# Final batch's tail: third early output projection, hidden layer split by token columns and evacuated on ScalarE, interleaved last FFN2 group, direct PSUM softmax division

A Trainium2 kernel in raw Bass for eight cores, reviewed for correctness before it was run.

## The reference

~~~python
import numpy as np
import jax
import jax.numpy as jnp
def _softmax(x, axis=-1):
    return jax.nn.softmax(x, axis=axis)
def _gelu(x):
    return jax.nn.gelu(x, approximate=True)
def _silu(x):
    return jax.nn.silu(x)
def _sigmoid(x):
    return jax.nn.sigmoid(x)
def _layernorm(x, axis=-1, eps=1e-5):
    m = jnp.mean(x, axis=axis, keepdims=True)
    v = jnp.var(x, axis=axis, keepdims=True)
    return (x - m) / jnp.sqrt(v + eps)
def _scatter_add(tgt, idx, src, axis=0):
    return tgt.at[idx].add(src)
def _segment_sum(src, seg, n):
    return jax.ops.segment_sum(src, seg, n)
kernel_name = 'mk_seq_postln_d1_jaxref_1024_fc5a3f'
def setup_inputs(seed: int = 0):
    np.random.seed(seed)
    _w = jnp.asarray
    def _L0_attn_setup():
        import jax, jax.numpy as jnp
        import numpy as np
        NUM_HEADS = 16
        key = jax.random.key(seed)
        ks = jax.random.split(key, 9)
        B, L, D = (8, 1024, 1024)
        H, dk, dv = (NUM_HEADS, 64, 64)
        s = 0.02
        return {'x': jax.random.normal(ks[0], (B, L, D), dtype=jnp.float32), 'Wq': jax.random.normal(ks[1], (D, H * dk), dtype=jnp.float32) * s, 'bq': jax.random.normal(ks[2], (H * dk,), dtype=jnp.float32) * s, 'Wk': jax.random.normal(ks[3], (D, H * dk), dtype=jnp.float32) * s, 'bk': jax.random.normal(ks[4], (H * dk,), dtype=jnp.float32) * s, 'Wv': jax.random.normal(ks[5], (D, H * dv), dtype=jnp.float32) * s, 'bv': jax.random.normal(ks[6], (H * dv,), dtype=jnp.float32) * s, 'Wo': jax.random.normal(ks[7], (H * dv, D), dtype=jnp.float32) * s, 'bo': jax.random.normal(ks[8], (D,), dtype=jnp.float32) * s}
    _L0_attn_in = _L0_attn_setup()
    def _L0_ffn_setup():
        import jax, jax.numpy as jnp
        import numpy as np
        EPS = 1e-05
        def _quantize(W):
            gamma = jnp.mean(jnp.abs(W))
            return jnp.clip(jnp.round(W / (gamma + EPS)), -1.0, 1.0)
        key = jax.random.key(seed)
        k_x, k_w1, k_b1, k_w2, k_b2 = jax.random.split(key, 5)
        n_embd = 1024
        d_ff = 4 * n_embd
        B, S = (4, 4096)
        bound1 = 1.0 / np.sqrt(n_embd)
        bound2 = 1.0 / np.sqrt(d_ff)
        x = jax.random.normal(k_x, (B, S, n_embd), dtype=jnp.float32)
        W1 = jax.random.uniform(k_w1, (d_ff, n_embd), jnp.float32, -bound1, bound1)
        b1 = jax.random.uniform(k_b1, (d_ff,), jnp.float32, -bound1, bound1)
        W2 = jax.random.uniform(k_w2, (n_embd, d_ff), jnp.float32, -bound2, bound2)
        b2 = jax.random.uniform(k_b2, (n_embd,), jnp.float32, -bound2, bound2)
        return {'x': x, 'W1': W1, 'b1': b1, 'W2': W2, 'b2': b2}
    _L0_ffn_in = _L0_ffn_setup()
    _d = {
        "L0_attn_x": _L0_attn_in["x"],
        "L0_attn_Wq": _L0_attn_in["Wq"],
        "L0_attn_bq": _L0_attn_in["bq"],
        "L0_attn_Wk": _L0_attn_in["Wk"],
        "L0_attn_bk": _L0_attn_in["bk"],
        "L0_attn_Wv": _L0_attn_in["Wv"],
        "L0_attn_bv": _L0_attn_in["bv"],
        "L0_attn_Wo": _L0_attn_in["Wo"],
        "L0_attn_bo": _L0_attn_in["bo"],
        "L0_ffn_W1": _L0_ffn_in["W1"],
        "L0_ffn_b1": _L0_ffn_in["b1"],
        "L0_ffn_W2": _L0_ffn_in["W2"],
        "L0_ffn_b2": _L0_ffn_in["b2"],
    }
    _x0 = _d["L0_attn_x"]
    _d["L0_attn_x"] = jax.random.normal(jax.random.fold_in(jax.random.key(seed), 1), (2, 8192, 1024), dtype=_x0.dtype)
    del _x0
    return _d
def reference(L0_attn_x, L0_attn_Wq, L0_attn_bq, L0_attn_Wk, L0_attn_bk, L0_attn_Wv, L0_attn_bv, L0_attn_Wo, L0_attn_bo, L0_ffn_W1, L0_ffn_b1, L0_ffn_W2, L0_ffn_b2):
    def _L0_attn_ref(x, Wq, bq, Wk, bk, Wv, bv, Wo, bo):
        import jax, jax.numpy as jnp
        import numpy as np
        NUM_HEADS = 16
        B, L, D = x.shape
        H = NUM_HEADS
        scale = 1.0 / jnp.sqrt(jnp.asarray(D, jnp.float32))
        Q = (x @ Wq + bq) * scale
        K = (x @ Wk + bk) * scale
        V = x @ Wv + bv
        dk = Q.shape[-1] // H
        dv = V.shape[-1] // H
        Qr = jnp.transpose(Q.reshape(B * H, dk, L), (0, 2, 1))
        Kr = K.reshape(B * H, dk, L)
        w = jnp.matmul(Qr, Kr)
        w = jax.nn.softmax(w.astype(jnp.float32), axis=-1).astype(w.dtype)
        Vr = jnp.transpose(V.reshape(B * H, dv, L), (0, 2, 1))
        a = jnp.matmul(w, Vr).reshape(B, L, D)
        return a @ Wo + bo
    def _L0_ffn_ref(x, W1, b1, W2, b2):
        import jax, jax.numpy as jnp
        import numpy as np
        EPS = 1e-05
        def _quantize(W):
            gamma = jnp.mean(jnp.abs(W))
            return jnp.clip(jnp.round(W / (gamma + EPS)), -1.0, 1.0)
        Wq1 = _quantize(W1)
        Wq2 = _quantize(W2)
        h = jax.nn.relu(jnp.einsum('bsd,fd->bsf', x, Wq1) + b1)
        out = jnp.einsum('bsf,df->bsd', h, Wq2) + b2
        return out
    x = L0_attn_x
    x = _layernorm(x + _L0_attn_ref(x, L0_attn_Wq, L0_attn_bq, L0_attn_Wk, L0_attn_bk, L0_attn_Wv, L0_attn_bv, L0_attn_Wo, L0_attn_bo), axis=-1)
    x = _layernorm(x + _L0_ffn_ref(x, L0_ffn_W1, L0_ffn_b1, L0_ffn_W2, L0_ffn_b2), axis=-1)
    return x
~~~

## The kernel before

This version passed the check below.

Parts that the change does not touch are left out, as marked.

~~~python
import numpy as np
import concourse.bass as bass
import concourse.mybir as mybir
from concourse.bass_utils import run_bass_kernel_spmd
from contextlib import ExitStack
F32 = mybir.dt.float32
BF16 = mybir.dt.bfloat16
AF = mybir.ActivationFunctionType
ALU = mybir.AluOpType
AX = mybir.AxisListType
AP = bass.AP
NB = 4
NP = 8
STEPS = 64
HSTEPS = NP * STEPS
TOTAL = NB * HSTEPS
DRAIN = 3
PTR = 12
QR = 3
WR = 6
CR = 3
OR = 4
THR_LAG = 30
O_AT = 28
SOFT_SCALE = float(2.0 ** -10)
LN_EPS = 1e-5
QN = 4096 * 1024
RECS = 8
X_LAG = 30
NORM_LAG = 3
EARLY = 2
LN_GAP = 13
RATE = 3.22
EXP_SLOTS = 4.2
PAUSE = 8
def slots_of(group):
    return 64 if group[0] == "f2" else 16
def ffn_groups(h, first=0):
    return ([("o", h, t) for t in range(first, 4)] + [("f1", h, i) for i in range(16)]
            + [("f2", h, i) for i in range(4)])
PRO = ([("k", 0, m) for m in range(4)] + [("q", 0, 0)] + [("v", 0, f) for f in range(4)])
ATT = ([("q", 0, m) for m in range(1, 4)] + [("k", h, m) for h in range(1, 4) for m in range(4)]
       + [("v", h, f) for h in range(1, 4) for f in range(4)]
       + [("q", h, m) for h in range(1, 4) for m in range(4)]
       + [g for h in range(3) for g in ffn_groups(h)] + [("o", NB - 1, t) for t in range(EARLY)])
TAIL = ffn_groups(NB - 1, EARLY)
GROUPS = PRO + ATT + TAIL
GIDX = {g: i for i, g in enumerate(GROUPS)}
NPRO, NATT = len(PRO), len(PRO) + len(ATT)
UNITS = [(p, g, (b + i) % 2, odd) for p in range(NB * NP) for b in range(16) for i in range(2)
         for g in (2 * b, 2 * b + 1) for odd in range(2)]
def value_count(p, g):
    return 64 * p + 4 * (g // 2) + 3 + g % 2
def is_switch(group, k):
    return k % 8 == 4 if group[0] == "f2" else k == 8
def plan():
    due, after = [0.0] * len(UNITS), TOTAL + 2.0
    for u in reversed(range(len(UNITS))):
        p, g, _, _ = UNITS[u]
        due[u] = min(STEPS * p + 2 * g + PTR - 2 + 0.67, after)
# ... lines 61 to 66 left out
    for s in range(TOTAL + DRAIN):
# ... lines 68 to 109 left out
        rows.append(row)
    assert u == len(UNITS) and G == NATT, (u, G, k)
    return rows, at, sums
SLOTS, FILL_AT, SUMS_AT = plan()
ENDS = {FILL_AT[G][-1]: G for G in range(NPRO, NATT)}
SUMS_TAKEN = {s: p for p, s in SUMS_AT.items()}
def bank(G):
    if G < NPRO:
        return G % 3, G - 3
    if G < NATT:
        return 0, (G - 1 if G > NPRO else 6)
    i = G - NATT
    return i % 3, (G - 3 if i >= 3 else G - 1 if i == 0 else -1)
def side_plan():
    ends, taken = set(ENDS), set(SUMS_AT.values())
    norm, prep = {}, {}
    def is_free(s, long):
        near = (s - 1, s, s + 1, s + 2) if long else (s - 1, s, s + 1)
        return not (s in norm or any(n in ends or n in taken for n in near))
    for p in range(NB * NP - 1):
        s = SUMS_AT[p] + 2
        for k in range(RECS + 2):
            while not is_free(s, False):
                s += 1
            norm[s] = (p, k)
            s += 1
    s = 6
    for i in range(128):
        while not is_free(s, i >= 64) or i >= 64 and s + 1 in norm:
            s += 1
        prep[s] = i
        s += 4 if i < 64 else 5
    return norm, prep
NORM, PREP = side_plan()
NORMED = {p: s for s, (p, k) in NORM.items() if k == RECS + 1}
assert all(NORMED[NP * h + 2 * t + 1] < FILL_AT[GIDX["o", h, t]][0] for _, h, t in ATT if _ == "o")
THR_AT = {s: i // 32 for s, i in PREP.items() if i in (31, 63)}
QUANT_AT = {i - 64: s for s, i in PREP.items() if i >= 64}
def chunk_group(c):
    h, i = c // 48, c % 48
    if i < 16:
        return GIDX["f1", h, i], True
    return GIDX["f2", h, (i - 16) // 8], (i - 16) % 8 == 7
def chunk_inc(c):
    return sum(1 for k in range(c + 1) if not chunk_group(k)[1])
CHUNK_INC = [chunk_inc(c) for c in range(48 * NB)]
def chunk_use(c, last):
    at, i = FILL_AT[chunk_group(c)[0]], c % 48
    return at[15 * last] if i < 16 else at[(i - 16) % 8 * 8 + 7 * last]
assert all(QUANT_AT[2 * c + 1] + 10 < chunk_use(c, 0) for c in range(32))
STAGED = [g for g in PRO + ATT if g[0] == "q" or (g[0] in "kv" and g[1] >= 1)]
SIDX = {g: i for i, g in enumerate(STAGED)}
def staged_count(n, ring):
    return sum(32 if STAGED[k][0] == "q" else 16 for k in range(n + 1) if k % ring == n % ring)
SR = 3
KV_AT = 26
def build_nc():
    nc = bass.Bass("TRN2", target_bir_lowering=False)
    def dram(name, shape, dtype=F32, kind="ExternalInput"):
        return nc.dram_tensor(name, shape, dtype, kind=kind)
    xh = dram("x", [2048, 1024])
    xth = dram("xT", [NB, 128, 4096])
    wh = {k: dram(n, [128, 8192]) for k, n in (("q", "Wq"), ("k", "Wk"), ("v", "Wv"), ("o", "Wo"))}
    bqh, bkh, boh, b2h = (dram(n, [1024]) for n in ("bq", "bk", "bo", "b2"))
# ... lines 174 to 189 left out
    K = alloc("K", [128, 4096], BF16)
    V = alloc("V", [128, 8192], BF16)
    Q = alloc("Q", [128, QR * 1024], BF16)
    PT = alloc("PT", [128, PTR * 1024], BF16)
# ... lines 194 to 217 left out
    W = {"k": alloc("Wk_sb", [128, 8192], BF16), "v": alloc("Wv_sb", [128, 8192], BF16)}
# ... lines 219 to 231 left out
    with ExitStack() as es:
        E = es.enter_context
        psS = E(nc.psum_tensor("psS", [128, 2048], F32))
        psO = E(nc.psum_tensor("psO", [128, 1024], F32))
        psF = E(nc.psum_tensor("psF", [128, 1024], F32))
        def sem(name):
            return E(nc.semaphore(name))
        sW = {k: sem(f"sW{k}") for k in "kqvo"}
        sXT = [sem(f"sXT{i}") for i in range(3)]
        sBias, sBias2 = sem("sBias"), sem("sBias2")
        sStg = [sem(f"sStg{i}") for i in range(SR)]
        sQ = [sem(f"sQ{i}") for i in range(QR)]
        sK = [sem(f"sK{i}") for i in range(4)]
        sV = [sem(f"sV{i}") for i in range(4)]
        sRing = [sem(f"sRing{i}") for i in range(WR)]
        sWch = [sem(f"sWch{i}") for i in range(CR)]
        sQw = [sem(f"sQw{i}") for i in range(OR)]
        sGs, sGr = sem("sGs"), sem("sGr")
        sX1 = [sem(f"sX1{i}") for i in range(4)]
        sY = [sem(f"sY{i}") for i in range(4)]
        sX1T = [sem(f"sX1T{i}") for i in range(2)]
        pS, pV, pF, pW, pX = sem("pS"), sem("pV"), sem("pF"), sem("pW"), sem("pX")
        aExp = sem("aExp")
        vInit, vEv, vO, vRec, vMul = sem("vInit"), sem("vEv"), sem("vO"), sem("vRec"), sem("vMul")
        vPrep, vGacc, vX1bf, vLn1, vY = sem("vPrep"), sem("vGacc"), sem("vX1bf"), sem("vLn1"), sem("vY")
        vMv, vSt, vOwn = sem("vMv"), sem("vSt"), sem("vOwn")
        gInit, gBo, gB2, gVar, gRstd = sem("gInit"), sem("gBo"), sem("gB2"), sem("gVar"), sem("gRstd")
        blk = E(nc.Block())
        def out_banks(G):
            i = bank(G)[0]
            if i == 0:
                return psF[:, 0:512], psF[:, 512:1024]
# ... lines 264 to 266 left out
        def _(e):
# ... lines 268 to 279 left out
            def load_x1(h, t):
                if h > 0:
                    e.wait_ge(sY[t], 16 * h)
                e.dma_start(x1[:, t * 1024:t * 1024 + 1024],
                            AP(xh, (h * 512 + t * 128) * 1024, [[1024, 128], [1, 1024]])).then_inc(sX1[t], 16)
            def add_bo(h, t):
                e.wait_ge(sX1[t], 16 * (h + 1))
                e.tensor_tensor(x1[:, t * 1024:t * 1024 + 1024], x1[:, t * 1024:t * 1024 + 1024],
                                bo_bc[:, :], ALU.add).then_inc(gBo, 1)
            def add_b2(h, t):
                e.wait_ge(vLn1, 4 * h + t + 1)
                e.tensor_tensor(x1[:, t * 1024:t * 1024 + 1024], x1[:, t * 1024:t * 1024 + 1024],
                                b2_bc[:, :], ALU.add).then_inc(gB2, 1)
            def inverse_std(t, n):
                inverse[0] += 1
                e.wait_ge(vMv, inverse[0])
                if inverse[0] > 1:
                    e.wait_ge(gRstd, inverse[0] - 1)
                e.tensor_scalar(vareps[:, 0:n], AP(mv, 2 * t + 1, [[8, 128], [2, n]]), LN_EPS, None, ALU.add
                                ).then_inc(gVar, 1)
                e.wait_ge(gVar, inverse[0])
                e.tensor_tensor(rstd[:, t:t + n], vareps[:, 0:n], mhalf[:, 0:n], ALU.pow).then_inc(gRstd, 1)
            inverse = [0]
            e.wait_ge(gInit, 1)
            e.wait_ge(sBias2, 2 * 16)
            for s in range(TOTAL):
# ... lines 306 to 309 left out
                if s in ENDS:
                    kind, h, i = GROUPS[ENDS[s]]
                    if (kind, h, i) == ("q", 0, 3):
                        e.wait_ge(pF, ENDS[s] + 1)
                        load_xt(3)
                    if kind == "v" and 4 * (h - 1) + i < 8:
                        m = 4 * (h - 1) + i
                        if m == 0:
                            e.wait_ge(pF, GIDX["k", 3, 3] + 1)
                        e.dma_start(Wo[:, m * 1024:m * 1024 + 1024],
                                    AP(wh["o"], m * 1024, [[8192, 128], [1, 1024]])).then_inc(sW["o"], 16)
                    if kind == "q" and h == 1:
                        load_x1(0, i)
                    if kind == "q" and h == 2:
                        add_bo(0, i)
                    if kind == "o":
                        add_b2(h, i)
                    if kind == "f2" and i % 2 == 1:
                        load_x1(h + 1, i - 1)
                        load_x1(h + 1, i)
                        add_bo(h + 1, i - 1)
                        add_bo(h + 1, i)
            for t in range(EARLY, 4):
                inverse_std(t, 1)
                add_b2(NB - 1, t)
            inverse_std(0, 2)
            inverse_std(2, 2)
        @blk.sync
        def _(e):
            e.dma_start(bk_bc[:, :], AP(bkh, 0, [[0, 128], [1, 1024]])).then_inc(sBias, 16)
            e.dma_start(bq_bc[:, :], AP(bqh, 0, [[0, 128], [1, 1024]])).then_inc(sBias, 16)
            e.dma_start(bvc[:, :], bvh.ap()[:, :]).then_inc(sBias, 16)
            e.dma_start(b1c[:, :], b1h.ap()[:, :]).then_inc(sBias, 16)
            def store_stage(G):
                kind, h, m = GROUPS[G]
                e.wait_ge(vEv, 2 * G + 2)
                n = SIDX[kind, h, m]
                at = (n % SR) * 1024
                if kind == "v":
                    e.dma_start(AP(vsh, h * 524288 + m * 1024, [[4096, 128], [1, 1024]]),
                                stg[:, at:at + 1024]).then_inc(sStg[n % SR], 16)
                    return
# ... lines 352 to 355 left out
                for par in range(2):
                    e.dma_start(AP(qsh, h * 524288 + (2 * m + par) * 1024, [[8192, 64], [1, 1024]]),
                                stg[64 * par:64 * par + 64, at:at + 1024]).then_inc(sStg[n % SR], 16)
            def load_q(p):
                h, j = p // NP, p % NP
# ... lines 361 to 364 left out
                for par in range(2):
                    e.dma_start(Q[64 * par:64 * par + 64, (p % QR) * 1024:(p % QR) * 1024 + 1024],
                                AP(qsh, h * 524288 + j * 1024, [[8192, 64], [1, 1024]])).then_inc(sQ[p % QR], 16)
            def load_kv(h, m):
                p = NP * h - 1
# ... lines 370 to 374 left out
                e.wait_ge(pS, STEPS * p + 16 * m + 16)
                e.dma_start(K[:, m * 1024:m * 1024 + 1024],
                            AP(ksh, h * 524288 + m * 1024, [[4096, 128], [1, 1024]])).then_inc(sK[m], 16)
                e.wait_ge(pV, value_count(p, 8 * m + 7))
                for j in (2 * m, 2 * m + 1):
                    e.dma_start(AP(V, j * 1024, [[8192, 128], [128, 8], [1, 64]]),
                                AP(vsh, h * 524288 + j * 64, [[4096, 128], [512, 8], [1, 64]])).then_inc(sV[m], 16)
            def load_chunk(c):
                if c >= WR:
                    G, ends = chunk_group(c - WR)
                    if ends:
                        e.wait_ge(pF, G + 1)
                    else:
                        e.wait_ge(pW, CHUNK_INC[c - WR])
                else:
                    e.wait_ge(pF, GIDX["q", 3, 3] + 1)
                i = c % 48
                if i < 16:
                    e.dma_start(ring[c % WR][:, :], AP(wq1h, i * 262144, [[2048, 128], [1, 2048]])
                                ).then_inc(sRing[c % WR], 16)
                else:
                    e.dma_start(ring[c % WR][:, :], AP(wq2h, (i % 16) * 262144, [[2048, 128], [1, 2048]])
                                ).then_inc(sRing[c % WR], 16)
            def prep_load(i):
                if i >= CR:
                    e.wait_ge(vPrep, i - CR + 1)
                src = w1h if i % 64 < 32 else w2h
                e.dma_start(Wch[:, (i % CR) * 1024:(i % CR) * 1024 + 1024],
                            AP(src, (i % 32 // 2) * 262144 + (i % 2) * 1024, [[2048, 128], [1, 1024]])
                            ).then_inc(sWch[i % CR], 16)
            def prep_store(i):
                e.wait_ge(vPrep, i + 1)
                dst = wq1h if i % 64 < 32 else wq2h
                e.dma_start(AP(dst, (i % 32 // 2) * 262144 + (i % 2) * 1024, [[2048, 128], [1, 1024]]),
                            qout[:, (i % OR) * 1024:(i % OR) * 1024 + 1024]).then_inc(sQw[i % OR], 16)
            def store_sum(w):
                e.wait_ge(vGacc, w + 1)
                e.dma_start(AP(gscrh, 128 * w, [[1, 128], [1, 1]]), gacc[:, w:w + 1]).then_inc(sGs, 16)
            def load_sum(w):
                e.wait_ge(sGs, 16 * (w + 1))
                e.dma_start(grow[:, :], AP(gscrh, 128 * w, [[0, 128], [1, 128]])).then_inc(sGr, 16)
            def transpose_x1(h, t):
                e.wait_ge(vX1bf, 4 * h + t + 1)
                e.dma_start_transpose(AP(x1T, t * 128, [[4096, 128], [512, 8], [1, 128]]),
                                      x1bf[t % 2][:, :]).then_inc(sX1T[t % 2], 16)
            def store_y(h, t):
                e.wait_ge(vY, 4 * h + t + 1)
                e.dma_start(AP(yh, (h * 512 + t * 128) * 1024, [[1024, 128], [1, 1024]]),
                            x1[:, t * 1024:t * 1024 + 1024]).then_inc(sY[t], 16)
            store_stage(GIDX["q", 0, 0])
            load_q(0)
            load_q(1)
            e.wait_ge(pS, 1)
            e.dma_start(bo_bc[:, :], AP(boh, 0, [[0, 128], [1, 1024]])).then_inc(sBias2, 16)
            e.dma_start(b2_bc[:, :], AP(b2h, 0, [[0, 128], [1, 1024]])).then_inc(sBias2, 16)
            for i in range(CR):
                prep_load(i)
            chunk = 0
            for s in range(TOTAL):
                if s in ENDS:
                    G = ENDS[s]
# ... lines 436 to 450 left out
                    store_sum(THR_AT[s])
                if s - THR_LAG // 2 in THR_AT:
                    load_sum(THR_AT[s - THR_LAG // 2])
                if s % STEPS == 20 and 2 <= s // STEPS + 1 < NB * NP:
                    load_q(s // STEPS + 1)
                if (s - KV_AT) % 16 == 0 and KV_AT <= (s + STEPS) % HSTEPS < KV_AT + STEPS:
                    h = (s + STEPS) // HSTEPS
                    if 1 <= h < NB:
                        load_kv(h, ((s + STEPS) % HSTEPS - KV_AT) // 16)
                while chunk < 48 * NB:
                    if chunk >= WR:
                        G, ends = chunk_group(chunk - WR)
                        if G >= NATT:
                            break
                        last = chunk_use(chunk - WR, 1)
                    else:
                        last = ENDS_OF["q", 3, 3]
                    if max(last, QUANT_AT[2 * chunk + 1] if chunk < 32 else 0) > s:
                        break
                    for n in (2 * chunk, 2 * chunk + 1) if chunk < 32 else ():
                        e.wait_ge(sQw[n % OR], 16 * (n // OR + 1))
                    load_chunk(chunk)
                    chunk += 1
            for t in range(EARLY, 4):
                transpose_x1(NB - 1, t)
            while chunk < 48 * NB:
                load_chunk(chunk)
                chunk += 1
            for t in range(4):
                store_y(NB - 1, t)
            for t in range(4):
                e.wait_ge(sY[t], 16 * NB)
        @blk.tensor
        def _(e):
            def group_wait(G, second):
                prev = bank(G)[1]
                if prev >= 0:
                    e.wait_ge(vEv, 2 * prev + 1 + second)
            def proj_operands(G, tile, kc, lo, hi):
                kind, h, i = GROUPS[G]
                w, x = W[kind], xT[h % 3]
                if kind == "v":
                    at = kc * 1024 + (2 * i + tile) * 128
                    return w[lo:hi, at:at + 128], x[lo:hi, kc * 512:kc * 512 + 512]
                at = kc * 1024 + tile * 512
                return x[lo:hi, kc * 512 + i * 128:kc * 512 + i * 128 + 128], w[lo:hi, at:at + 512]
            def out_operands(G, tile, m, lo, hi):
                t, at = GROUPS[G][2], m * 1024 + tile * 512
                return A2[lo:hi, m * 512 + t * 128:m * 512 + t * 128 + 128], Wo[lo:hi, at:at + 512]
            def ffn1_operands(G, tile, kc, lo, hi):
                _, h, i = GROUPS[G]
                at = tile * 1024 + kc * 128
                return ring[(48 * h + i) % WR][lo:hi, at:at + 128], x1T[lo:hi, kc * 512:kc * 512 + 512]
            def ffn2_operands(G, tile, oc, lo, hi):
                _, h, i = GROUPS[G]
                c = 48 * h + 16 + 8 * i + oc // 4
                at = oc * 512 + (i // 2 * 2 + tile) * 128
                return hT[lo:hi, at:at + 128], ring[c % WR][lo:hi, (oc % 4) * 512:(oc % 4) * 512 + 512]
            OPERANDS = {"k": proj_operands, "q": proj_operands, "v": proj_operands, "o": out_operands,
                        "f1": ffn1_operands, "f2": ffn2_operands}
            def group_inputs(G):
                kind, h, i = GROUPS[G]
                if kind in "kqv" and (i == 0 or G == NPRO):
                    e.wait_ge(sXT[h % 3], 16 * (h // 3 + 1))
                    e.wait_ge(sW[kind], 16)
                if kind == "o":
                    if i == 0:
                        e.wait_ge(sW["o"], 16 * 8)
                    e.wait_ge(vMul, 2 * (NP * h + 2 * i + 2))
                if kind == "f1":
                    if i == 0:
                        e.wait_ge(sX1T[0], 32 * (h + 1))
                        e.wait_ge(sX1T[1], 32 * (h + 1))
                    c = 48 * h + i
                    e.wait_ge(sRing[c % WR], 16 * (c // WR + 1))
                if kind == "f2" and i == 0:
                    e.wait_ge(vEv, 2 * G)
            def chunk_input(G, oc):
                _, h, i = GROUPS[G]
                c = 48 * h + 16 + 8 * i + oc // 4
                e.wait_ge(sRing[c % WR], 16 * (c // WR + 1))
            switches = [0]
            def filler_slots(G):
                kind = GROUPS[G][0]
                n = slots_of(GROUPS[G])
                X, Y = out_banks(G)
                def one(tile, kc, upper, out):
                    lo = 64 * upper
                    st, mv_ = OPERANDS[kind](G, tile, kc, lo, lo + 64)
                    first = k == 0
                    return e.matmul(out, st, mv_, start=first, stop=(k == n - 1), tile_position=(lo, 0))
                group_inputs(G)
                for k in range(n):
                    if kind == "f2":
                        c, u = k // 8, k % 8
                        kc, side = 4 * c + u % 4, (u // 4 + c) % 2
# ... lines 547 to 550 left out
                    if side == 0:
                        if k == 0:
                            group_wait(G, 0)
                        mm = one(0, kc, 0, X)
                        if k == 0:
                            group_wait(G, 1)
                        last = one(1, kc, 1, Y)
                    else:
                        mm = one(0, kc, 1, X)
                        last = one(1, kc, 0, Y)
                    if is_switch(GROUPS[G], k):
                        mm._wait_ge(pX, switches[0])
                    if k == n - 1:
                        last.then_inc(pF, 1)
                    elif is_switch(GROUPS[G], k + 1):
                        switches[0] += 1
                        last.then_inc(pX, 1)
                    elif kind == "f2" and k % 8 == 7:
                        last.then_inc(pW, 1)
                    yield
            def whole_group(G):
                kind = GROUPS[G][0]
                n = slots_of(GROUPS[G]) // 2
                X, Y = out_banks(G)
                group_inputs(G)
                for kc in range(n):
                    if kind == "f2" and kc % 4 == 0:
                        chunk_input(G, kc)
                    for tile, out in enumerate((X, Y)):
                        if kc == 0:
                            group_wait(G, tile)
                        st, mv_ = OPERANDS[kind](G, tile, kc, 0, 128)
                        mm = e.matmul(out, st, mv_, start=(kc == 0), stop=(kc == n - 1))
                    if kc == n - 1:
                        mm.then_inc(pF, 1)
                    elif kind == "f2" and kc % 4 == 3:
                        mm.then_inc(pW, 1)
            def filler():
                for G in range(NPRO, NATT):
                    yield from filler_slots(G)
            def scores(s):
                p, r = s // STEPS, s % STEPS
                h, g, half = p // NP, r // 2, r % 2
                if r == 0:
                    e.wait_ge(sQ[p % QR], 32 * (p // QR + 1))
                if p % NP == 0 and h >= 1 and r % 16 == 0:
                    e.wait_ge(sK[r // 16], 16 * h)
                if s == 0:
                    e.wait_ge(vEv, 2 * NPRO)
                at, q = (s % 2) * 1024, (p % QR) * 1024 + half * 512
                mm = e.matmul(psS[:, at:at + 512], K[0:64, g * 128:g * 128 + 128], Q[0:64, q:q + 512],
                              start=True, stop=True, tile_position=(0, 0))
                if s >= 2:
                    mm._wait_ge(aExp, s - 1)
                e.matmul(psS[:, at + 512:at + 1024], K[64:128, g * 128:g * 128 + 128], Q[64:128, q:q + 512],
                         start=True, stop=True, tile_position=(64, 0)).then_inc(pS, 1)
            side_now, done_units = [0], [0]
            def values(s, p, g, side, odd):
                h, m, fb, first = p // NP, g // 8, g % 8, side == g // 2 % 2
                if g == 0 and first and odd == 0 and p >= 1:
                    e.wait_ge(vO, p)
                if p % NP == 0 and h >= 1 and fb == 0 and first and odd == 0:
                    e.wait_ge(sV[m], 32 * h)
                if s >= TOTAL:
                    e.wait_ge(aExp, STEPS * p + 2 * g + 2)
                v = ((2 * m + odd) * 8 + fb) * 128
                def one(half, upper):
                    lo, at = 64 * upper, ((STEPS * p + 2 * g + half) % PTR) * 1024 + odd * 512
                    return e.matmul(psO[:, half * 512:half * 512 + 512], V[lo:lo + 64, v:v + 128],
# ... lines 620 to 622 left out
                if side != side_now[0]:
                    mm._wait_ge(pV, done_units[0])
                    side_now[0] = side
                last = one(1, 1 - side)
                if odd == 1:
                    last.then_inc(pV, 1)
                    done_units[0] += 1
            for G in range(NPRO):
                whole_group(G)
            fill = filler()
            for s in range(TOTAL + DRAIN):
                if s < TOTAL:
                    scores(s)
                for slot in SLOTS[s]:
                    if slot in FILL_AT:
                        next(fill)
                    else:
                        values(s, *slot)
            for _ in fill:
                pass
            for G in range(NATT, len(GROUPS)):
                whole_group(G)
        @blk.scalar
        def _(e):
            e.wait_ge(vInit, 1)
            e.activation(warm[0:1, 8:16], warm[0:1, 0:8], AF.Exp)
            for s in range(TOTAL):
                if s >= PTR and s % 2 == 0:
                    e.wait_ge(pV, value_count((s - PTR) // STEPS, (s - PTR) % STEPS // 2))
                e.activation(PT[:, (s % PTR) * 1024:(s % PTR) * 1024 + 1024],
                             psS[:, (s % 2) * 1024:(s % 2) * 1024 + 1024], AF.Exp, scale=SOFT_SCALE
                             )._wait_ge(pS, s + 1).then_inc(aExp, 1)
        @blk.vector
        def _(e):
            own = [0]
            def done(ins):
                own[0] += 1
                ins.then_inc(vOwn, 1)
                e.wait_ge(vOwn, own[0])
            e.memset(warm[0:1, 0:8], 0.0).then_inc(vInit, 1)
            e.memset(AP(V, 64, [[8192, 128], [128, 64], [1, 64]]), 1.0)
            def evacuate(G):
                kind, h, i = GROUPS[G]
                X, Y = out_banks(G)
                e.wait_ge(pF, G + 1)
                for tile, ps in enumerate((X, Y)):
                    if kind in "kqv":
                        n, at = SIDX.get((kind, h, i)), i * 1024 + tile * 512
# ... lines 671 to 691 left out
                    else:
# ... lines 693 to 695 left out
                        at = t * 1024 + (i % 2) * 512
                        ins = e.tensor_tensor(x1[:, at:at + 512], ps, x1[:, at:at + 512], ALU.add)
                    ins.then_inc(vEv, 1)
                if kind == "o":
                    half_moments(G, i, 0)
                    half_moments(G, i, 1)
                    moments((i,))
                if kind == "f2":
                    half_moments(G, i // 2 * 2, i % 2)
                    half_moments(G, i // 2 * 2 + 1, i % 2)
                    if i % 2 == 1:
                        moments((i - 1, i))
            def half_moments(G, t, half):
                e.wait_ge(vEv, 2 * G + 1 + (half if GROUPS[G][0] == "o" else t % 2))
                if half == 0 and moved[0] > 0:
                    e.wait_ge(vMv, moved[0])
                at = t * 1024 + half * 512
                e.bn_stats(stats[:, t * 12 + half * 6:t * 12 + half * 6 + 6], x1[:, at:at + 512]).then_inc(vSt, 1)
                halves[0] += 1
            def moments(tiles):
                e.wait_ge(vSt, halves[0])
                for t in tiles:
                    ins = e.bn_aggr(mv[:, 2 * t:2 * t + 2], stats[:, t * 12:t * 12 + 12])
                ins.then_inc(vMv, 1)
                moved[0] += 1
                e.wait_ge(vMv, moved[0])
            moved, halves, normed = [0], [0], [0]
            def norm1(h, t):
                normed[0] += 1
                e.wait_ge(gRstd, normed[0])
                k = 2 * h + t // 2
                if k >= 1:
                    e.wait_ge(sX1T[t % 2], 16 * k)
                x = x1[:, t * 1024:t * 1024 + 1024]
                e.tensor_scalar(x1bf[t % 2][:, :], x, mv[:, 2 * t:2 * t + 1], rstd[:, t:t + 1],
                                ALU.subtract, ALU.mult).then_inc(vX1bf, 1)
                e.wait_ge(vX1bf, 4 * h + t + 1)
                e.tensor_scalar(x, x, mv[:, 2 * t:2 * t + 1], rstd[:, t:t + 1],
                                ALU.subtract, ALU.mult).then_inc(vLn1, 1)
            def norm2(h, t):
                if t % 2 == 0:
                    normed[0] += 1
                e.wait_ge(gRstd, normed[0])
                x = x1[:, t * 1024:t * 1024 + 1024]
                e.tensor_scalar(x, x, mv[:, 2 * t:2 * t + 1], rstd[:, t:t + 1],
                                ALU.subtract, ALU.mult).then_inc(vY, 1)
            def normalize(G):
                kind, h, i = GROUPS[G]
                if kind == "o":
# ... lines 745 to 748 left out
            def prepare(i):
# ... lines 750 to 765 left out
                e.scalar_tensor_tensor(qout[:, q:q + 1024], Wch[:, c:c + 1024], thr[:, 2 * w:2 * w + 1], tq[:, :],
                                       ALU.is_gt, ALU.subtract).then_inc(vPrep, 1)
            def threshold(w):
                e.wait_ge(sGr, 16 * (w + 1))
                done(e.reduce_sum(gsum[:, w:w + 1], grow[:, :], AX.X))
                c1, c2 = 0.5 / QN, 0.5 * LN_EPS
                e.tensor_scalar(thr[:, 2 * w:2 * w + 1], gsum[:, w:w + 1], c1, c2, ALU.mult, ALU.add)
                done(e.tensor_scalar(thr[:, 2 * w + 1:2 * w + 2], gsum[:, w:w + 1], -c1, -c2, ALU.mult, ALU.add))
            def take_sums(p):
                e.wait_ge(pV, STEPS * (p + 1))
                if p >= 1:
                    e.wait_ge(vMul, 2 * p)
                e.tensor_copy(o_sb[:, 0:512], psO[:, 0:512])
                e.tensor_copy(o_sb[:, 512:1024], psO[:, 512:1024]).then_inc(vO, 1)
            def invert(p, k):
                if k == 0:
                    e.wait_ge(vO, p + 1)
                c = k * (1024 // RECS)
                e.reciprocal(rec[:, c:c + 1024 // RECS], o_sb[64:128, c:c + 1024 // RECS]).then_inc(vRec, 1)
            def divide(p, par):
                if par == 0:
                    e.wait_ge(vRec, RECS * (p + 1))
                e.tensor_tensor(AP(A2, par * 64 * 4096 + (p % NP) * 64, [[4096, 64], [512, 8], [1, 64]]),
                                AP(o_sb, par, [[1024, 64], [2, 8], [16, 64]]),
                                AP(rec, par, [[1024, 64], [2, 8], [16, 64]]), ALU.mult).then_inc(vMul, 1)
            def normalize_queries(p, k):
                if k < RECS:
                    invert(p, k)
                else:
                    divide(p, k - RECS)
            e.wait_ge(sBias, 4 * 16)
            for G in range(NPRO):
                evacuate(G)
            thr_due = {}
            for s in range(TOTAL + 2):
                if s in ENDS:
                    evacuate(ENDS[s])
                if s - NORM_LAG in ENDS:
                    normalize(ENDS[s - NORM_LAG])
                if s in SUMS_TAKEN and SUMS_TAKEN[s] < NB * NP - 1:
                    take_sums(SUMS_TAKEN[s])
                if s in NORM:
                    normalize_queries(*NORM[s])
                if s in PREP:
                    prepare(PREP[s])
                    if s in THR_AT:
                        thr_due[s + THR_LAG] = THR_AT[s]
                if s in thr_due:
                    threshold(thr_due[s])
            p = NB * NP - 1
            take_sums(p)
            for G in ENDS.values():
                if FILL_AT[G][-1] + NORM_LAG >= TOTAL + 2:
                    normalize(G)
            for k in range(RECS + 2):
                normalize_queries(p, k)
            for G in range(NATT, len(GROUPS)):
                evacuate(G)
                normalize(G)
    return nc
ENDS_OF = {GROUPS[G]: s for s, G in ENDS.items()}
def kernel(L0_attn_x, L0_attn_Wq, L0_attn_bq, L0_attn_Wk, L0_attn_bk,
           L0_attn_Wv, L0_attn_bv, L0_attn_Wo, L0_attn_bo,
           L0_ffn_W1, L0_ffn_b1, L0_ffn_W2, L0_ffn_b2):
    def f32(a):
        return np.ascontiguousarray(np.asarray(a, dtype=np.float32))
    def rows(w):
        return f32(f32(w).reshape(8, 128, 1024).transpose(1, 0, 2).reshape(128, 8192))
# ... lines 834 to 851 left out
~~~

## The change

The change shortens the serial tail after the last attention step. Three of the last batch's four output-projection tiles now run inside the attention loop. The first half of FFN1 can therefore start on 384 token columns (`e1`) while the fourth tile is projected, normalised and transposed, and `g1` fills in the remaining 128 columns later. ScalarE, idle after its exponentials, takes over ReLU evacuation in the tail, and the last softmax division reads `psO` directly. The last FFN2 group finishes its two tiles at different times, so the evacuation and statistics of the first overlap the remaining matmuls of the second.

~~~diff
--- before.py
+++ after.py
@@ -27,9 +27,9 @@
 QN = 4096 * 1024
 RECS = 8
 X_LAG = 30
 NORM_LAG = 3
-EARLY = 2
+EARLY = 3
 LN_GAP = 13
 RATE = 3.22
 EXP_SLOTS = 4.2
 PAUSE = 8
@@ -42,9 +42,13 @@
 ATT = ([("q", 0, m) for m in range(1, 4)] + [("k", h, m) for h in range(1, 4) for m in range(4)]
        + [("v", h, f) for h in range(1, 4) for f in range(4)]
        + [("q", h, m) for h in range(1, 4) for m in range(4)]
        + [g for h in range(3) for g in ffn_groups(h)] + [("o", NB - 1, t) for t in range(EARLY)])
-TAIL = ffn_groups(NB - 1, EARLY)
+E1 = 8
+TAIL = ([("e1", NB - 1, i) for i in range(E1 // 2)] + [("o", NB - 1, 3)]
+        + [("e1", NB - 1, i) for i in range(E1 // 2, E1)] + [("f1", NB - 1, i) for i in range(E1, 16)]
+        + [("g1", NB - 1, i) for i in range(E1)] + [("f2", NB - 1, i) for i in range(4)])
+HIDDEN = {"e1": (0, 384), "f1": (0, 512), "g1": (384, 512)}
 GROUPS = PRO + ATT + TAIL
 GIDX = {g: i for i, g in enumerate(GROUPS)}
 NPRO, NATT = len(PRO), len(PRO) + len(ATT)
 UNITS = [(p, g, (b + i) % 2, odd) for p in range(NB * NP) for b in range(16) for i in range(2)
@@ -119,8 +123,10 @@
     if G < NATT:
         return 0, (G - 1 if G > NPRO else 6)
     i = G - NATT
     return i % 3, (G - 3 if i >= 3 else G - 1 if i == 0 else -1)
+BY_ACT = {G for G in range(NATT, len(GROUPS)) if GROUPS[G][0] in HIDDEN}
+TAKEN = {G: 2 * sum(1 for k in range(G) if (k in BY_ACT) == (G in BY_ACT)) for G in range(len(GROUPS))}
 def side_plan():
     ends, taken = set(ENDS), set(SUMS_AT.values())
     norm, prep = {}, {}
     def is_free(s, long):
@@ -144,19 +150,18 @@
 NORMED = {p: s for s, (p, k) in NORM.items() if k == RECS + 1}
 assert all(NORMED[NP * h + 2 * t + 1] < FILL_AT[GIDX["o", h, t]][0] for _, h, t in ATT if _ == "o")
 THR_AT = {s: i // 32 for s, i in PREP.items() if i in (31, 63)}
 QUANT_AT = {i - 64: s for s, i in PREP.items() if i >= 64}
-def chunk_group(c):
-    h, i = c // 48, c % 48
-    if i < 16:
-        return GIDX["f1", h, i], True
-    return GIDX["f2", h, (i - 16) // 8], (i - 16) % 8 == 7
-def chunk_inc(c):
-    return sum(1 for k in range(c + 1) if not chunk_group(k)[1])
-CHUNK_INC = [chunk_inc(c) for c in range(48 * NB)]
+CHUNKS = [c for G, (kind, h, i) in enumerate(GROUPS)
+          for c in ([(G, i, True)] if kind in HIDDEN else
+                    [(G, 16 + (i % 2) * 8 + k, k == 7) for k in range(8)] if kind == "f2" else [])]
+CHUNK = {}
+for number, (G, _, _) in enumerate(CHUNKS):
+    CHUNK.setdefault(G, number)
+CHUNK_INC = [sum(1 for _, _, last in CHUNKS[:c + 1] if not last) for c in range(len(CHUNKS))]
 def chunk_use(c, last):
-    at, i = FILL_AT[chunk_group(c)[0]], c % 48
-    return at[15 * last] if i < 16 else at[(i - 16) % 8 * 8 + 7 * last]
+    at, i = FILL_AT[CHUNKS[c][0]], CHUNKS[c][1]
+    return at[15 * last] if i < 16 else at[i % 8 * 8 + 7 * last]
 assert all(QUANT_AT[2 * c + 1] + 10 < chunk_use(c, 0) for c in range(32))
 STAGED = [g for g in PRO + ATT if g[0] == "q" or (g[0] in "kv" and g[1] >= 1)]
 SIDX = {g: i for i, g in enumerate(STAGED)}
 def staged_count(n, ring):
@@ -250,9 +255,10 @@
         sX1 = [sem(f"sX1{i}") for i in range(4)]
         sY = [sem(f"sY{i}") for i in range(4)]
         sX1T = [sem(f"sX1T{i}") for i in range(2)]
         pS, pV, pF, pW, pX = sem("pS"), sem("pV"), sem("pF"), sem("pW"), sem("pX")
-        aExp = sem("aExp")
+        pT = sem("pT")
+        aExp, aEv = sem("aExp"), sem("aEv")
         vInit, vEv, vO, vRec, vMul = sem("vInit"), sem("vEv"), sem("vO"), sem("vRec"), sem("vMul")
         vPrep, vGacc, vX1bf, vLn1, vY = sem("vPrep"), sem("vGacc"), sem("vX1bf"), sem("vLn1"), sem("vY")
         vMv, vSt, vOwn = sem("vMv"), sem("vSt"), sem("vOwn")
         gInit, gBo, gB2, gVar, gRstd = sem("gInit"), sem("gBo"), sem("gB2"), sem("gVar"), sem("gRstd")
@@ -328,13 +334,13 @@
                         load_x1(h + 1, i - 1)
                         load_x1(h + 1, i)
                         add_bo(h + 1, i - 1)
                         add_bo(h + 1, i)
-            for t in range(EARLY, 4):
-                inverse_std(t, 1)
-                add_b2(NB - 1, t)
+            inverse_std(3, 1)
+            add_b2(NB - 1, 3)
             inverse_std(0, 2)
-            inverse_std(2, 2)
+            inverse_std(2, 1)
+            inverse_std(3, 1)
         @blk.sync
         def _(e):
             e.dma_start(bk_bc[:, :], AP(bkh, 0, [[0, 128], [1, 1024]])).then_inc(sBias, 16)
             e.dma_start(bq_bc[:, :], AP(bqh, 0, [[0, 128], [1, 1024]])).then_inc(sBias, 16)
@@ -380,21 +386,21 @@
                     e.dma_start(AP(V, j * 1024, [[8192, 128], [128, 8], [1, 64]]),
                                 AP(vsh, h * 524288 + j * 64, [[4096, 128], [512, 8], [1, 64]])).then_inc(sV[m], 16)
             def load_chunk(c):
                 if c >= WR:
-                    G, ends = chunk_group(c - WR)
+                    G, _, ends = CHUNKS[c - WR]
                     if ends:
                         e.wait_ge(pF, G + 1)
                     else:
                         e.wait_ge(pW, CHUNK_INC[c - WR])
                 else:
                     e.wait_ge(pF, GIDX["q", 3, 3] + 1)
-                i = c % 48
+                i = CHUNKS[c][1]
                 if i < 16:
                     e.dma_start(ring[c % WR][:, :], AP(wq1h, i * 262144, [[2048, 128], [1, 2048]])
                                 ).then_inc(sRing[c % WR], 16)
                 else:
-                    e.dma_start(ring[c % WR][:, :], AP(wq2h, (i % 16) * 262144, [[2048, 128], [1, 2048]])
+                    e.dma_start(ring[c % WR][:, :], AP(wq2h, (i - 16) * 262144, [[2048, 128], [1, 2048]])
                                 ).then_inc(sRing[c % WR], 16)
             def prep_load(i):
                 if i >= CR:
                     e.wait_ge(vPrep, i - CR + 1)
@@ -456,12 +462,11 @@
                 if (s - KV_AT) % 16 == 0 and KV_AT <= (s + STEPS) % HSTEPS < KV_AT + STEPS:
                     h = (s + STEPS) // HSTEPS
                     if 1 <= h < NB:
                         load_kv(h, ((s + STEPS) % HSTEPS - KV_AT) // 16)
-                while chunk < 48 * NB:
+                while chunk < len(CHUNKS):
                     if chunk >= WR:
-                        G, ends = chunk_group(chunk - WR)
-                        if G >= NATT:
+                        if CHUNKS[chunk - WR][0] >= NATT:
                             break
                         last = chunk_use(chunk - WR, 1)
                     else:
                         last = ENDS_OF["q", 3, 3]
@@ -470,23 +475,28 @@
                     for n in (2 * chunk, 2 * chunk + 1) if chunk < 32 else ():
                         e.wait_ge(sQw[n % OR], 16 * (n // OR + 1))
                     load_chunk(chunk)
                     chunk += 1
-            for t in range(EARLY, 4):
-                transpose_x1(NB - 1, t)
-            while chunk < 48 * NB:
+            while chunk < len(CHUNKS):
+                if CHUNKS[chunk][0] == GIDX["f1", NB - 1, E1 + 3]:
+                    transpose_x1(NB - 1, 3)
                 load_chunk(chunk)
                 chunk += 1
+            store_y(NB - 1, 0)
+            store_y(NB - 1, 1)
+            for t in (2, 3):
+                for half in range(2):
+                    e.wait_ge(vY, 4 * NB - 1 + (t - 2) * 2 + half)
+                    e.dma_start(AP(yh, ((NB - 1) * 512 + t * 128) * 1024 + half * 512, [[1024, 128], [1, 512]]),
+                                x1[:, t * 1024 + half * 512:t * 1024 + half * 512 + 512]).then_inc(sY[t], 16)
             for t in range(4):
-                store_y(NB - 1, t)
-            for t in range(4):
-                e.wait_ge(sY[t], 16 * NB)
+                e.wait_ge(sY[t], 16 * NB + (16 if t >= 2 else 0))
         @blk.tensor
         def _(e):
             def group_wait(G, second):
                 prev = bank(G)[1]
                 if prev >= 0:
-                    e.wait_ge(vEv, 2 * prev + 1 + second)
+                    e.wait_ge(aEv if prev in BY_ACT else vEv, TAKEN[prev] + 1 + second)
             def proj_operands(G, tile, kc, lo, hi):
                 kind, h, i = GROUPS[G]
                 w, x = W[kind], xT[h % 3]
                 if kind == "v":
@@ -497,18 +507,19 @@
             def out_operands(G, tile, m, lo, hi):
                 t, at = GROUPS[G][2], m * 1024 + tile * 512
                 return A2[lo:hi, m * 512 + t * 128:m * 512 + t * 128 + 128], Wo[lo:hi, at:at + 512]
             def ffn1_operands(G, tile, kc, lo, hi):
-                _, h, i = GROUPS[G]
+                first, end = HIDDEN[GROUPS[G][0]]
                 at = tile * 1024 + kc * 128
-                return ring[(48 * h + i) % WR][lo:hi, at:at + 128], x1T[lo:hi, kc * 512:kc * 512 + 512]
+                return (ring[CHUNK[G] % WR][lo:hi, at:at + 128],
+                        x1T[lo:hi, kc * 512 + first:kc * 512 + end])
             def ffn2_operands(G, tile, oc, lo, hi):
                 _, h, i = GROUPS[G]
-                c = 48 * h + 16 + 8 * i + oc // 4
+                c = CHUNK[G] + oc // 4
                 at = oc * 512 + (i // 2 * 2 + tile) * 128
                 return hT[lo:hi, at:at + 128], ring[c % WR][lo:hi, (oc % 4) * 512:(oc % 4) * 512 + 512]
             OPERANDS = {"k": proj_operands, "q": proj_operands, "v": proj_operands, "o": out_operands,
-                        "f1": ffn1_operands, "f2": ffn2_operands}
+                        "e1": ffn1_operands, "f1": ffn1_operands, "g1": ffn1_operands, "f2": ffn2_operands}
             def group_inputs(G):
                 kind, h, i = GROUPS[G]
                 if kind in "kqv" and (i == 0 or G == NPRO):
                     e.wait_ge(sXT[h % 3], 16 * (h // 3 + 1))
@@ -516,19 +527,18 @@
                 if kind == "o":
                     if i == 0:
                         e.wait_ge(sW["o"], 16 * 8)
                     e.wait_ge(vMul, 2 * (NP * h + 2 * i + 2))
-                if kind == "f1":
-                    if i == 0:
+                if kind in HIDDEN:
+                    if i == 0 or (kind, h, i) == ("f1", NB - 1, E1):
                         e.wait_ge(sX1T[0], 32 * (h + 1))
-                        e.wait_ge(sX1T[1], 32 * (h + 1))
-                    c = 48 * h + i
+                        e.wait_ge(sX1T[1], 32 * (h + 1) - (16 if kind == "e1" else 0))
+                    c = CHUNK[G]
                     e.wait_ge(sRing[c % WR], 16 * (c // WR + 1))
                 if kind == "f2" and i == 0:
-                    e.wait_ge(vEv, 2 * G)
+                    e.wait_ge(aEv if G - 1 in BY_ACT else vEv, TAKEN[G - 1] + 2)
             def chunk_input(G, oc):
-                _, h, i = GROUPS[G]
-                c = 48 * h + 16 + 8 * i + oc // 4
+                c = CHUNK[G] + oc // 4
                 e.wait_ge(sRing[c % WR], 16 * (c // WR + 1))
             switches = [0]
             def filler_slots(G):
                 kind = GROUPS[G][0]
@@ -579,12 +589,29 @@
                     for tile, out in enumerate((X, Y)):
                         if kc == 0:
                             group_wait(G, tile)
                         st, mv_ = OPERANDS[kind](G, tile, kc, 0, 128)
-                        mm = e.matmul(out, st, mv_, start=(kc == 0), stop=(kc == n - 1))
+                        first, end = HIDDEN.get(kind, (0, 512))
+                        mm = e.matmul(out[:, 0:end - first], st, mv_, start=(kc == 0), stop=(kc == n - 1))
                     if kc == n - 1:
                         mm.then_inc(pF, 1)
                     elif kind == "f2" and kc % 4 == 3:
+                        mm.then_inc(pW, 1)
+            def last_group(G):
+                order = [(0, 0), (0, 1)] + [x for k in range(6) for x in ((0, k + 2), (1, k))] + [(1, 6), (1, 7)]
+                X, Y = out_banks(G)
+                group_inputs(G)
+                for tile, c in order:
+                    for oc in range(4 * c, 4 * c + 4):
+                        if tile == 0 and oc % 4 == 0:
+                            chunk_input(G, oc)
+                        if oc == 0:
+                            group_wait(G, tile)
+                        st, mv_ = ffn2_operands(G, tile, oc, 0, 128)
+                        mm = e.matmul(Y if tile else X, st, mv_, start=(oc == 0), stop=(oc == 31))
+                    if c == 7:
+                        mm.then_inc(pF if tile else pT, 1)
+                    elif tile == 1:
                         mm.then_inc(pW, 1)
             def filler():
                 for G in range(NPRO, NATT):
                     yield from filler_slots(G)
@@ -639,10 +666,11 @@
                     else:
                         values(s, *slot)
             for _ in fill:
                 pass
-            for G in range(NATT, len(GROUPS)):
+            for G in range(NATT, len(GROUPS) - 1):
                 whole_group(G)
+            last_group(len(GROUPS) - 1)
         @blk.scalar
         def _(e):
             e.wait_ge(vInit, 1)
             e.activation(warm[0:1, 8:16], warm[0:1, 0:8], AF.Exp)
@@ -651,8 +679,17 @@
                     e.wait_ge(pV, value_count((s - PTR) // STEPS, (s - PTR) % STEPS // 2))
                 e.activation(PT[:, (s % PTR) * 1024:(s % PTR) * 1024 + 1024],
                              psS[:, (s % 2) * 1024:(s % 2) * 1024 + 1024], AF.Exp, scale=SOFT_SCALE
                              )._wait_ge(pS, s + 1).then_inc(aExp, 1)
+            for G in range(NATT, len(GROUPS)):
+                if G in BY_ACT:
+                    kind, _, i = GROUPS[G]
+                    first, end = HIDDEN[kind]
+                    e.wait_ge(pF, G + 1)
+                    for tile, ps in enumerate(out_banks(G)):
+                        oc = 2 * i + tile
+                        e.activation(hT[:, oc * 512 + first:oc * 512 + end], ps[:, 0:end - first], AF.Relu,
+                                     bias=b1c[:, oc:oc + 1]).then_inc(aEv, 1)
         @blk.vector
         def _(e):
             own = [0]
             def done(ins):
@@ -705,9 +742,9 @@
                     half_moments(G, i // 2 * 2 + 1, i % 2)
                     if i % 2 == 1:
                         moments((i - 1, i))
             def half_moments(G, t, half):
-                e.wait_ge(vEv, 2 * G + 1 + (half if GROUPS[G][0] == "o" else t % 2))
+                e.wait_ge(vEv, TAKEN[G] + 1 + (half if GROUPS[G][0] == "o" else t % 2))
                 if half == 0 and moved[0] > 0:
                     e.wait_ge(vMv, moved[0])
                 at = t * 1024 + half * 512
                 e.bn_stats(stats[:, t * 12 + half * 6:t * 12 + half * 6 + 6], x1[:, at:at + 512]).then_inc(vSt, 1)
@@ -777,17 +814,21 @@
                     e.wait_ge(vMul, 2 * p)
                 e.tensor_copy(o_sb[:, 0:512], psO[:, 0:512])
                 e.tensor_copy(o_sb[:, 512:1024], psO[:, 512:1024]).then_inc(vO, 1)
             def invert(p, k):
+                last = p == NB * NP - 1
                 if k == 0:
-                    e.wait_ge(vO, p + 1)
+                    e.wait_ge(pV if last else vO, 64 * (p + 1) if last else p + 1)
+                if last and k == 0:
+                    e.wait_ge(vMul, 2 * p)
                 c = k * (1024 // RECS)
-                e.reciprocal(rec[:, c:c + 1024 // RECS], o_sb[64:128, c:c + 1024 // RECS]).then_inc(vRec, 1)
+                sums = psO if last else o_sb
+                e.reciprocal(rec[:, c:c + 1024 // RECS], sums[64:128, c:c + 1024 // RECS]).then_inc(vRec, 1)
             def divide(p, par):
                 if par == 0:
                     e.wait_ge(vRec, RECS * (p + 1))
                 e.tensor_tensor(AP(A2, par * 64 * 4096 + (p % NP) * 64, [[4096, 64], [512, 8], [1, 64]]),
-                                AP(o_sb, par, [[1024, 64], [2, 8], [16, 64]]),
+                                AP(psO if p == NB * NP - 1 else o_sb, par, [[1024, 64], [2, 8], [16, 64]]),
                                 AP(rec, par, [[1024, 64], [2, 8], [16, 64]]), ALU.mult).then_inc(vMul, 1)
             def normalize_queries(p, k):
                 if k < RECS:
                     invert(p, k)
@@ -812,17 +853,30 @@
                         thr_due[s + THR_LAG] = THR_AT[s]
                 if s in thr_due:
                     threshold(thr_due[s])
             p = NB * NP - 1
-            take_sums(p)
             for G in ENDS.values():
                 if FILL_AT[G][-1] + NORM_LAG >= TOTAL + 2:
                     normalize(G)
             for k in range(RECS + 2):
                 normalize_queries(p, k)
-            for G in range(NATT, len(GROUPS)):
-                evacuate(G)
-                normalize(G)
+            for G in range(NATT, len(GROUPS) - 1):
+                if G not in BY_ACT:
+                    evacuate(G)
+                    normalize(G)
+            G = len(GROUPS) - 1
+            for t, ps, ready, count in ((2, out_banks(G)[0], pT, 1), (3, out_banks(G)[1], pF, G + 1)):
+                at = t * 1024 + 512
+                e.wait_ge(ready, count)
+                e.tensor_tensor(x1[:, at:at + 512], ps, x1[:, at:at + 512], ALU.add).then_inc(vEv, 1)
+                half_moments(G, t, 1)
+                moments((t,))
+            for t in (2, 3):
+                normed[0] += 1
+                e.wait_ge(gRstd, normed[0])
+                for at in (t * 1024, t * 1024 + 512):
+                    e.tensor_scalar(x1[:, at:at + 512], x1[:, at:at + 512], mv[:, 2 * t:2 * t + 1], rstd[:, t:t + 1],
+                                    ALU.subtract, ALU.mult).then_inc(vY, 1)
     return nc
 ENDS_OF = {GROUPS[G]: s for s, G in ENDS.items()}
 def kernel(L0_attn_x, L0_attn_Wq, L0_attn_bq, L0_attn_Wk, L0_attn_bk,
            L0_attn_Wv, L0_attn_bv, L0_attn_Wo, L0_attn_bo,
~~~

## The check

The check is the build for the chip, then a run in the instruction-level simulator with its race detector on. The run must end, and the outputs must be finite and agree with the reference within bounds. The ways it can end:

A. it passes
B. a data race: two accesses to the same memory (SBUF, PSUM or DRAM) that nothing orders, a PSUM bank conflict among them
C. a semaphore race: a wait that different increments can meet, or an increment or clear that is not ordered with a wait and can change what the wait sees
D. deadlock or hang: instructions wait on each other for ever, whether the build finds the cycle, the simulator stops, or the run times out
E. NaN or inf turns up in an output or on the way
F. wrong values: finite, but they differ from the reference by more than the check allows
G. a read of memory that was never written or still holds another tile's data, or an access out of bounds
H. the build refuses the kernel: no space, an operand or instruction that the hardware rules do not allow, or a check of the builder such as low-precision accumulation
I. the chip stops the program with an error

## The review, before the run

Group counts: PRO has 9 groups and ATT has 39+72+3 = 114, so NATT = 123. TAIL has 29, for 152 in all. `BY_ACT` holds 24 groups.

**Evacuation semaphores.** The old `2*G` no longer holds once two engines evacuate.
- `TAKEN` counts per class. It is 246 for `o(3,3)` and 248 to 254 for the `f2` groups.
- `aEv` ends at 48, which is exactly the `TAKEN[G - 1] + 2` that `f2(3,0)` waits for.
- The last group raises `vEv` to 255 and 256, and `half_moments` waits for 254+1+t%2. These match.

**PSUM banks.** Tail banks rotate `i % 3`, and each wait names the engine that evacuates `prev`. For example, `e1(3,6)` waits for `vEv` of `o(3,3)`, while `o(3,3)` waits for `aEv` of `e1(3,1)`. `e1(3,0)` waits for `vEv` of `o(3,2)`. In the last group VectorE reads X after `pT` while PE still writes Y, which is a different 2 KiB bank. Nothing writes `psO` after `pV` reaches 64·32 = 2048, so the direct read is safe. `rec` is guarded by `vMul >= 62`.

**x1T.** `e1` reads columns 0..383 of each 512 block, and the transpose of tile 3 writes 384..511. They run together but are byte-disjoint. `e1(3,0)` needs `sX1T[0] >= 128` (tiles 0 and 2) and `sX1T[1] >= 112` (tile 1). Tile 3's transpose is caused by `o(3,3)`, which PE issues after that wait, so it cannot satisfy the 112. `f1(3,8)` and `g1(3,0)` wait for 128 on both.

**hT.** `e1` and `g1` together cover oc 0..15, and `f1(3,8..15)` covers the rest. ScalarE writes only after `pF` of a tail group, so the `f2(2,*)` reads are finished. ScalarE never waits for `sBias`. `b1c` is still ordered for it: VectorE waits for `sBias`, raises `vEv`, PE waits for that, and ScalarE waits for PE.

**Weight ring.** There are 144+56 = 200 chunks. The main loop can load at most up to chunk 149, since 150 breaks on `CHUNKS[144][0] >= NATT`. The transpose trigger is chunk 155, so it always falls in the tail loop. Before it, chunk 154 waits for `e1(3,4)`, which does not need tile 3. There is no cycle. In `last_group`, tile 0 leads tile 1 by at most three chunks of a six-slot ring. `pW` rises only after tile 1 has used a chunk, giving 105+1 for chunk 192, equal to `CHUNK_INC[192]`.

**Statistics and output.**
- There are 16+6+1+2 = 25 `vMv` increments and 25 `inverse_std` calls, in the same order. `normed` matches them.
- `gB2` is covered for the last group, because `f2(3,2)` has already evacuated both tiles on VectorE.
- `vY` runs 13, 14 for the whole tiles and 15..18 for the half tiles. The sync waits are `4 * NB - 1 + (t - 2) * 2 + half` = 15..18.
- `sY[2]` and `sY[3]` reach 48+32 = 80, as awaited.

**Operand rules.** The division has one PSUM input and one SBUF input, within VectorE's limit as the Trainium skill's PSUM page states it. Matmul widths of 384 and 128 fit a bank. ReLU is a filler function present in every activation set.

**Least trusted place.** This is where `plan()` ends `o(3,2)`. The GpSimd and sync loops stop at `TOTAL` = 2048, and the explicit tail now covers only tile 3. If `o(3,2)` ended at 2048 or later, its `inverse_std`, `add_b2` or transpose would be skipped and PE would wait for ever on `sX1T[0]`.

An estimate uses about 1.22 filler slots per step. `o(2,3)` starts near 1564 and FFN1 near 1583, so the 512 FFN slots end near 1990. Three projections then end around 2030 to 2035. Total demand is 6496 slots against roughly 6600 at `RATE`. That fits, but with little slack and with part of `plan()` unseen. The asserts guard completion and the `NORMED` order.

Chances: A 73%, B 6%, C 2%, D 9%, E 1%, F 3%, G 2%, H 3%, I 1%.

Forecast: A

## The result

The version passed the check. It also gave the right result on a Trainium2 chip.

## Which parts matter

Each of these was run through the same check:

- the change without its part at lines 587 to 709 (from `mm.then_inc(pW, 1)`) of the kernel before: deadlocked ("DeadlockException: Deadlock detected! / simulate(): machine quiescent with 5 timeline(s) still parked — deadlock: /   core 0 I-1455: parked on SemWait { wait: SyncWait { sync_type: semaphore, id: 150, ant_name: Some("pF"), wait_mode: sem_ge_imm, wait_value: Some(127), wait_reg: None }, receive_overhead_ns: 0 }")
- the change without its part at lines 781 to 824 (from `if k == 0:`) of the kernel before: was refused by the build ("IndexError: slice (Some(4096), Some(4608), None) for dimension 1 is out of range [0, 4096] for [128, 4096] /   line 879, in kernel: nc = build_nc() /   line 692, in build_nc: @blk.vector")

## Why

The change splits evacuation between two engines, reorders the tail and drops one PSUM copy. It holds because each split counter is counted on the engine that raises it. NATT is 123; `e1` takes groups 123 to 126, `o(3,3)` 127, `e1` again 128 to 131, `f1` 132 to 139, `g1` 140 to 147 and `f2` 148 to 151.

**Two evacuators.** `e.wait_ge(aEv if prev in BY_ACT else vEv, TAKEN[prev] + 1 + second)` picks the semaphore by the engine that empties the bank.
- The first run with a part left out removed ScalarE's ReLU loop, among other lines.
- In code order, PE calls `whole_group` for 123, 124, 125, then 126. Group 126 is tail index 3, so its `prev` is 123 and it needs `aEv` at 1. Nothing raises that now, and PE stops before group 126's first matmul.
- Sync's tail loop loads chunks 150, 151, 152, then 153. Chunk 153 waits on `CHUNKS[147]`, which is group 126, so on `pF` at 127.
- That is the printed wait. Sync waits for PE, and PE waits for an increment that was removed.

**VectorE's share.** The second run removed the new `if G not in BY_ACT:` loop along with the direct PSUM division and the last-group code. The old loop then treats `e1` as `f2`. With i = 4 the tile index becomes 4 and the column 4·1024 = 4096, which fits the printed slice 4096 to 4608 of a 4096-wide tensor. The line that computes `t` is left out above, so this is an inference. The build stopped first, so this run says nothing about the division from `psO`.

**x1T.** `e1` reads columns 0 to 383 of each 512, and tile 3's transpose writes 384 to 511. `32 * (h + 1) - (16 if kind == "e1" else 0)` gives 112, met by tile 1. `f1(3,8)` and `g1(3,0)` demand 128. Demanding 128 in `e1` would deadlock: tile 3's transpose depends on `o(3,3)`, which PE issues later (not run).

**Place of the transpose.** It is issued before chunk 155. Chunk 158 waits for chunk 152, which `f1(3,8)` uses, and `f1(3,8)` needs the transpose. A trigger at `E1 + 7` (chunk 159) would put load 158 ahead of the transpose and close a cycle (not run).

**Weight ring.** In `last_group`, tile 0 runs ahead of tile 1, and only tile 1 raises `pW` (`elif tile == 1:`). Before that group `pW` is 84 + 21 = 105, and chunk 198 waits for 106, reached once tile 1 has used chunk 192. Raising it on tile 0 would let chunk 198 overwrite slot 0 while tile 1 still needs it (not run).

**Division from psO.** `invert` waits for `pV` at 64·32 = 2048, so the last value matmul is done, and for `vMul` at 62, so `rec` is free. The division has one PSUM and one SBUF input.

**Output.** The half tiles raise `vY` to 15 through 18, which are sync's waits. `sY[2]` and `sY[3]` end at 48 + 32 = 80, as awaited.

**What the evidence does not settle.** The end step of `o(3,2)` lies partly in lines left out. The pass shows it comes early enough, not by how much. No run isolates the direct division or `last_group`, and no timing is shown.

## On a chip

This version also gave the right result on a Trainium2 chip, so what remains open is whether other timings would. The Trainium skill's PSUM page says engines meeting in one bank and quadrant raise an error and mostly spoil the data. VectorE draining X while PE fills Y therefore rests on the two being separate banks, which `psF[:, 0:512], psF[:, 512:1024]` shows for only one of the three bank pairs; the last group uses pair 1 (28 % 3), whose lines are left out.

## The review in hindsight

The review was right, and counting both evacuation semaphores to their ends decided it: `vEv` to 256, `aEv` to 48, with the `prev` of three of the six cross-engine groups named (those of `f2(3,0)` to `f2(3,2)` were not). The first run with a part left out confirmed that this pairing carries the tail. The chunk numbering it worked out (144 + 56, transpose at 155) also reproduces the `pF` value of 127 in the tool's message.

It was sound to name the end of `o(3,2)` as the least trusted place, to give the estimate with its thin margin, and to say that part of `plan()` was unseen. The pass closes that doubt.

One statement was firmer than its support. "Nothing writes `psO` after `pV` reaches 64·32 = 2048" depends on where tail bank pairs 1 and 2 lie, and those lines are left out above. `e1(3,1)` and `e1(3,2)` enter these pairs with `prev` equal to -1, so without any evacuation wait, and they run before `o(3,3)`, the group that waits for the last division. The race detector's clean run closes this; the review did not.

## What to carry to other kernels

When evacuation is split between two engines, give each its own counter, recount every wait that used the old joint number, and check that the old engine skips the moved groups; of the two runs with parts left out, one deadlocked and the other was refused by the build. When a tail is reordered, write out the load order beside the matmul order and find the first ring load that waits for a group after the moved step. A printed wait value can then be traced to its group by that same count.
